# A change to a kernel

A Trainium2 kernel in Tile for eight cores. Each change is traced through the code before it is run; then its result is given, and at the end why.

## The reference

~~~python
import numpy as np
import jax
import jax.numpy as jnp
def _softmax(x, axis=-1):
    return jax.nn.softmax(x, axis=axis)
def _gelu(x):
    return jax.nn.gelu(x, approximate=True)
def _silu(x):
    return jax.nn.silu(x)
def _sigmoid(x):
    return jax.nn.sigmoid(x)
def _layernorm(x, axis=-1, eps=1e-05):
    m = jnp.mean(x, axis=axis, keepdims=True)
    v = jnp.var(x, axis=axis, keepdims=True)
    return (x - m) / jnp.sqrt(v + eps)
def _scatter_add(tgt, idx, src, axis=0):
    return tgt.at[idx].add(src)
def _segment_sum(src, seg, n):
    return jax.ops.segment_sum(src, seg, n)
kernel_name = 'mk_seq_postln_d1_jaxref_r4_0fdc2e'
def setup_float32(seed: int=0):
    np.random.seed(seed)
    _w = jnp.asarray
    def _L0_attn_setup():
        import jax, jax.numpy as jnp
        import numpy as np
        LN_EPS = 1e-05
        def _phi(x):
            return jax.nn.elu(x) + 1.0
        key = jax.random.key(0)
        ks = jax.random.split(key, 5)
        B, N, D = (4, 2048, 256)
        s = 1.0 / np.sqrt(D)
        return {'H': jax.random.normal(ks[0], (B, N, D), dtype=jnp.float32), 'W_qkv': jax.random.normal(ks[1], (3 * D, D), dtype=jnp.float32) * s, 'b_qkv': jax.random.normal(ks[2], (3 * D,), dtype=jnp.float32) * 0.01, 'W_proj': jax.random.normal(ks[3], (D, D), dtype=jnp.float32) * s, 'b_proj': jax.random.normal(ks[4], (D,), dtype=jnp.float32) * 0.01, 'gamma': jnp.ones((D,), dtype=jnp.float32), 'beta': jnp.zeros((D,), dtype=jnp.float32)}
    _L0_attn_in = _L0_attn_setup()
    def _L0_ffn_setup():
        import jax, jax.numpy as jnp
        import numpy as np
        B, S, H = (4, 512, 256)
        E = 8
        GS = 2
        NG = E // GS
        F = int(H * 4 * (2.0 / 3.0))
        key = jax.random.key(0)
        ks = jax.random.split(key, 7)
        sc_h = 1.0 / np.sqrt(H)
        sc_f = 1.0 / np.sqrt(F)
        return {'x': jax.random.normal(ks[0], (B, S, H), dtype=jnp.float32), 'Wr': jax.random.normal(ks[1], (H, E), dtype=jnp.float32) * sc_h, 'br': jnp.zeros((E,), dtype=jnp.float32), 'W_up': jax.random.normal(ks[2], (NG, H, F), dtype=jnp.float32) * sc_h, 'b_up': jax.random.normal(ks[3], (NG, F), dtype=jnp.float32) * 0.01, 'W_down': jax.random.normal(ks[4], (E, F, H), dtype=jnp.float32) * sc_f, 'b_down': jax.random.normal(ks[5], (E, H), dtype=jnp.float32) * 0.01}
    _L0_ffn_in = _L0_ffn_setup()
    _d = {'L0_attn_H': _L0_attn_in['H'], 'L0_attn_W_qkv': _L0_attn_in['W_qkv'], 'L0_attn_b_qkv': _L0_attn_in['b_qkv'], 'L0_attn_W_proj': _L0_attn_in['W_proj'], 'L0_attn_b_proj': _L0_attn_in['b_proj'], 'L0_attn_gamma': _L0_attn_in['gamma'], 'L0_attn_beta': _L0_attn_in['beta'], 'L0_ffn_Wr': _L0_ffn_in['Wr'], 'L0_ffn_br': _L0_ffn_in['br'], 'L0_ffn_W_up': _L0_ffn_in['W_up'], 'L0_ffn_b_up': _L0_ffn_in['b_up'], 'L0_ffn_W_down': _L0_ffn_in['W_down'], 'L0_ffn_b_down': _L0_ffn_in['b_down']}
    _x0 = _d['L0_attn_H']
    _d['L0_attn_H'] = jax.random.normal(jax.random.fold_in(jax.random.key(0), 1), (1, 4096, 256), dtype=_x0.dtype)
    del _x0
    return _d
def reference_float32(L0_attn_H, L0_attn_W_qkv, L0_attn_b_qkv, L0_attn_W_proj, L0_attn_b_proj, L0_attn_gamma, L0_attn_beta, L0_ffn_Wr, L0_ffn_br, L0_ffn_W_up, L0_ffn_b_up, L0_ffn_W_down, L0_ffn_b_down):
    def _L0_attn_ref(H, W_qkv, b_qkv, W_proj, b_proj, gamma, beta):
        import jax, jax.numpy as jnp
        import numpy as np
        LN_EPS = 1e-05
        def _phi(x):
            return jax.nn.elu(x) + 1.0
        B, N, D = H.shape
        num_heads = 16
        head_dim = D // num_heads
        residual = H
        qkv = jnp.einsum('bnd,ed->bne', H, W_qkv) + b_qkv
        qkv = qkv.reshape(B, N, 3, num_heads, head_dim).transpose(2, 0, 3, 1, 4)
        q, k, v = (qkv[0], qkv[1], qkv[2])
        q = _phi(q)
        k = _phi(k)
        kv = jnp.einsum('bhnd,bhnv->bhdv', k, v)
        k1 = k.sum(axis=2)
        qkv_out = jnp.einsum('bhnd,bhdv->bhnv', q, kv)
        qk1 = jnp.sum(q * k1[:, :, None, :], axis=-1, keepdims=True)
        out = qkv_out / jnp.clip(qk1, 1e-06, None)
        out = out.reshape(B, N, D)
        out = jnp.einsum('bnd,ed->bne', out, W_proj) + b_proj
        mu = out.mean(axis=-1, keepdims=True)
        var = out.var(axis=-1, keepdims=True)
        out = (out - mu) * jax.lax.rsqrt(var + LN_EPS) * gamma + beta
        return out + residual
    def _L0_ffn_ref(x, Wr, br, W_up, b_up, W_down, b_down):
        import jax, jax.numpy as jnp
        import numpy as np
        B, S, H = (4, 512, 256)
        E = 8
        GS = 2
        NG = E // GS
        F = int(H * 4 * (2.0 / 3.0))
        b, s, h = x.shape
        n_tok = b * s
        k = n_tok // E
        xf = x.reshape(n_tok, h)
        logits = xf @ Wr + br
        Sm = jax.nn.softmax(logits, axis=-1)
        G_t, idx_t = jax.lax.top_k(Sm.T, k)
        G = G_t.T
        idx = idx_t.T
        tokens = xf[idx]
        group = jnp.arange(E) // GS
        Wu = W_up[group]
        bu = b_up[group]
        mid = jax.nn.silu(jnp.einsum('keh,ehf->kef', tokens, Wu) + bu)
        out = jnp.einsum('kef,efh->keh', mid, W_down) + b_down
        y = jnp.zeros_like(xf).at[idx].add(G[..., None] * out)
        return y.reshape(b, s, h)
    x = L0_attn_H
    x = _layernorm(x + _L0_attn_ref(x, L0_attn_W_qkv, L0_attn_b_qkv, L0_attn_W_proj, L0_attn_b_proj, L0_attn_gamma, L0_attn_beta), axis=-1)
    x = _layernorm(x + _L0_ffn_ref(x, L0_ffn_Wr, L0_ffn_br, L0_ffn_W_up, L0_ffn_b_up, L0_ffn_W_down, L0_ffn_b_down), axis=-1)
    return x
_drawn_inputs = setup_float32
def setup_float32(seed=0):
    import zlib
    import numpy as np
    out = dict(_drawn_inputs(seed))
    spreads = {'L0_attn_gamma': (1.0, 0.2), 'L0_attn_beta': (0.0, 0.1), 'L0_ffn_br': (0.0, 0.1)}
    factors = {'L0_ffn_b_up': 25.214, 'L0_ffn_b_down': 8.0}
    for name, (base, spread) in spreads.items():
        noise = np.random.default_rng([zlib.crc32(name.encode()), seed]).standard_normal(out[name].shape)
        drawn = base * np.exp(spread * noise) if base else spread * noise
        out[name] = jnp.asarray(drawn.astype(out[name].dtype))
    for name, factor in factors.items():
        out[name] = (out[name] * factor).astype(out[name].dtype)
    return out
def setup_inputs():
    return {k: jnp.asarray(v).astype(jnp.bfloat16) for k, v in setup_float32(0).items()}
def reference(**inputs):
    out = reference_float32(**{k: v.astype(jnp.float32) for k, v in inputs.items()})
    return jax.tree.map(lambda v: v.astype(jnp.bfloat16), out)
~~~

## The kernel

This version passes the check below.

~~~python
import concourse.bass as bass
from concourse import mybir
from concourse.masks import make_identity
F32 = mybir.dt.float32
BF = mybir.dt.bfloat16
ACT = mybir.ActivationFunctionType
ALU = mybir.AluOpType
AX = mybir.AxisListType
GROUPS = [list(range(8))]
LN_EPS = 1e-5
F = 682
REM = 42
M = 15
GPE = 31
NR = 6
SHARED = [
    ("xa", [128, 8, 256], BF),
    ("kva", [128, 8, 34], F32),
    ("Se", [128, 8, 4], F32),
    ("ths", [128, 8], F32),
] + [(f"allo{T}", [128, 8, 256], BF) for T in range(4)]
def input_shard_spec():
    return {"L0_attn_H": (None, ("core_a", "core_b", "hbm"), None)}
def kernel(tc, ins, outs):
    with (
        tc.sbuf_pool(name="cst", bufs=1) as cst,
        tc.sbuf_pool(name="wk", bufs=4) as wk,
        tc.psum_pool(name="pst", bufs=1) as pst,
        tc.psum_pool(name="pss", bufs=2) as pss,
    ):
        shared = [cst.tile(shape, dt, name=nm) for nm, shape, dt in SHARED]
        with tc.manual_schedule():
            with tc.collective(replica_groups=GROUPS, shared_outs=[t[:] for t in shared], sems=9) as cc:
                body(tc, ins, outs, cst, wk, pst, pss, cc, shared)
def body(tc, ins, outs, cst, wk, pst, pss, cc, shared):
    xa, kva, Se, ths, *allo = shared
    nc = tc.nc
    x = ins["L0_attn_H"]
    out = outs[0]
    DV, AC, PE, PL = nc.vector, nc.scalar, nc.tensor, nc.gpsimd
    def C(shape, dt, nm):
        return cst.tile(shape, dt, name=nm)
    cnt = {"tr": 0}
    def mm(shape, dt, i):
        return pst.tile(shape, dt, name=f"mm{i}")
    def tr(shape, dt, i=None):
        if i is None:
            i = cnt["tr"] % 2
            cnt["tr"] += 1
        return pst.tile(shape, dt, name=f"tr{i}")
    def sm(shape, dt):
        return pss.tile(shape, dt, name="sm")
    wqv = ins["L0_attn_W_qkv"].rearrange("(j p) d -> p j d", p=128)
    x_sb = C([128, 4, 256], BF, "x_sb")
    nc.sync.dma_start(out=x_sb[:], in_=x[0].rearrange("(p t) d -> p t d", t=4))
    wkv_sb = C([128, 4, 256], BF, "wkv_sb")
    AC.dma_start(out=wkv_sb[:], in_=wqv[:, 2:6])
    bqz = C([128, 512], BF, "bqz")
    AC.preload_act_table_set("natural_log_exp_and_others")
    xs = C([128, 8, 256], BF, "xs")
    xv = x[0].rearrange("(a r j) d -> a j r d", a=2, r=8)
    for hh in range(4):
        nc.sync.dma_start(out=xs[32 * hh : 32 * hh + 32], in_=xv[hh % 2])
    wp_sb = C([128, 2, 256], BF, "wp_sb")
    nc.sync.dma_start(out=wp_sb[:], in_=ins["L0_attn_W_proj"].rearrange("(j p) d -> p j d", p=128))
    wq_sb = C([128, 2, 256], BF, "wq_sb")
    nc.sync.dma_start(out=wq_sb[:], in_=wqv[:, 0:2])
    bqT = C([128, 2], BF, "bqT")
    nc.sync.dma_start(out=bqT[:], in_=ins["L0_attn_b_qkv"][0:256].rearrange("(j p) -> p j", p=128))
    bpT = C([128, 2], BF, "bpT")
    nc.sync.dma_start(out=bpT[:], in_=ins["L0_attn_b_proj"].rearrange("(j p) -> p j", p=128))
    gam = C([128, 256], BF, "gam")
    nc.sync.dma_start(out=gam[:], in_=ins["L0_attn_gamma"][None, :].to_broadcast([128, 256]))
    bet = C([128, 256], BF, "bet")
    nc.sync.dma_start(out=bet[:], in_=ins["L0_attn_beta"][None, :].to_broadcast([128, 256]))
    wr_sb = C([128, 2, 8], BF, "wr_sb")
    wrv = ins["L0_ffn_Wr"].rearrange("(k p) e -> p k e", p=128)
    wr_raw = C([128, 2, 8], BF, "wr_raw")
    nc.sync.dma_start(out=wr_raw[:], in_=wrv)
    br_raw = C([1, 8], BF, "br_raw")
    nc.sync.dma_start(out=br_raw[:], in_=ins["L0_ffn_br"][None, :])
    br_sb = C([128, 8], BF, "br_sb")
    DV.memset(br_sb[:], 0.0)
    bu4 = C([4, F], BF, "bu4")
    nc.sync.dma_start(out=bu4[:], in_=ins["L0_ffn_b_up"][:, :])
    ones = C([128, 512], BF, "ones")
    DV.memset(ones[:], 1.0)
    DV.memset(bqz[:], 0.0)
    AC.dma_start(out=bqz[0:1, :], in_=ins["L0_attn_b_qkv"][None, 256:768])
    one0 = C([128, 128], BF, "one0")
    DV.memset(one0[:], 0.0)
    DV.memset(one0[0:1, :], 1.0)
    dst = C([128, NR], F32, "dst")
    for rd in range(NR):
        DV.memset(dst[:, rd : rd + 1], 16.0 ** -(rd + 1))
    epst = C([128, 1], F32, "epst")
    DV.memset(epst[:], LN_EPS)
    eps_4 = C([128, 1], F32, "eps_4")
    DV.memset(eps_4[:], 4 * LN_EPS)
    eps4 = C([128, 1], F32, "eps4")
    DV.memset(eps4[:], LN_EPS / 4)
    wur = C([128, 2, 2, 128], BF, "wur")
    DV.memset(wur[:], 0.0)
    burb = C([128, 2], BF, "burb")
    DV.memset(burb[:], 0.0)
    wT = C([128, 4, 128], BF, "wT")
    DV.memset(wT[:], 0.0)
    wdr = C([128, 3, 256], BF, "wdr")
    DV.memset(wdr[:], 0.0)
    midr = C([128, 2, 512], BF, "midr")
    DV.memset(midr[96:128, 1, :], 0.0)
    DV.memset(midr[96:104, 1, :], 1.0)
    wu = [C([128, 2, F], BF, f"wu{g}") for g in range(4)]
    wd = [C([128, 5, 2, 256], BF, f"wd{g}") for g in range(4)]
    def load_up(g):
        nc.sync.dma_start(out=wu[g][:], in_=ins["L0_ffn_W_up"][g].rearrange("(k p) f -> p k f", p=128))
        for i in range(2 if g == 3 else 1):
            r0 = REM * (g % 3 + i)
            nc.sync.dma_start(out=burb[r0 : r0 + REM, g // 3 : g // 3 + 1],
                              in_=ins["L0_ffn_b_up"][g, 640:682].rearrange("(p o) -> p o", o=1))
    def load_down(g):
        for e in range(2):
            src = ins["L0_ffn_W_down"][2 * g + e]
            nc.sync.dma_start(out=wd[g][:, :, e, :], in_=src[0:640].rearrange("(k p) d -> p k d", p=128))
            r0, j = (REM * g, e) if g < 3 else (REM * e, 2)
            nc.sync.dma_start(out=wdr[r0 : r0 + REM, j, :], in_=src[640:682])
    ident = C([128, 128], BF, "ident")
    make_identity(nc, ident[:])
    bmask = C([128, 8], F32, "bmask")
    PL.memset(bmask[:], 1.0)
    PL.affine_select(out=bmask[:], in_=bmask[:], compare_op=ALU.is_ge, fill=0.0, base=0,
                     pattern=[[-16, 8]], channel_multiplier=1)
    PL.affine_select(out=bmask[:], in_=bmask[:], compare_op=ALU.is_ge, fill=0.0, base=15,
                     pattern=[[16, 8]], channel_multiplier=-1)
    v_sb = C([128, 4, 16, 17], BF, "v_sb")
    PL.memset(v_sb[:, :, :, 16:17], 1.0)
    cm = C([128, 2, 256], BF, "cm")
    PL.memset(cm[:], -1.0 / 256)
    for j in range(2):
        blk = cm[:, j, 128 * j : 128 * j + 128]
        PL.tensor_tensor(blk, blk, ident[:], ALU.add)
    iot = C([128, M], F32, "iot")
    PL.iota(iot[:], pattern=[[1, M]], base=1, channel_multiplier=0, allow_small_or_imprecise_dtypes=True)
    Ls = [C([128, M], F32, f"L{i}") for i in range(NR)]
    PL.tensor_scalar(Ls[0][:], iot[:], 1.0 / 16, None, ALU.mult)
    lo = C([128, 1], F32, "lo0")
    PL.memset(lo[:], 0.0)
    inc = cc.remote_dma_broadcast_einops(xa[:], xs[:].rearrange("p s d -> p (s d)"), remote_sem=cc.sems[0],
                                         rearrange="R p (S t) -> S p R t")
    cc.wait_inc(cc.sems[0], inc, acquire=[xa[:]])
    wpp = C([128, 2, 2, 128], BF, "wpp")
    for j in range(2):
        PL.tensor_copy(wpp[:, j].rearrange("p t (c w) -> p t c w", c=4),
                       wp_sb[:, j, :].rearrange("p (c t w) -> p t c w", c=4, t=2))
    nbq = C([128, 2], F32, "nbq")
    PL.tensor_scalar(nbq[:], bqT[:], -1.0, None, ALU.mult)
    bq1 = C([128, 2], F32, "bq1")
    PL.tensor_scalar(bq1[:], bqT[:], 1.0, None, ALU.add)
    bqf = C([128, 2], F32, "bqf")
    PL.tensor_copy(bqf[:], bqT[:])
    sel = C([128, 3, 128], BF, "sel")
    PL.memset(sel[:], 1.0)
    for j in range(2):
        PL.affine_select(out=sel[:, j], in_=sel[:, j], compare_op=ALU.is_ge, fill=0.0, base=3 * REM * j,
                         pattern=[[1, 128]], channel_multiplier=-REM)
        PL.affine_select(out=sel[:, j], in_=sel[:, j], compare_op=ALU.is_ge, fill=0.0, base=REM - 1 - 3 * REM * j,
                         pattern=[[-1, 128]], channel_multiplier=REM)
    bet2 = C([128, 256], BF, "bet2")
    PL.tensor_scalar(bet2[:], bet[:], 0.5, None, ALU.mult)
    xb = C([128, 4, 256], F32, "xb")
    def xbeta(T):
        for u in range(2):
            sl = slice(64 * u, 64 * u + 64)
            PL.tensor_tensor(xb[sl, T, :], xa[sl, 2 * T + u, :], bet2[sl], ALU.add)
    def rstd(dst, src, n, nm):
        l = C([128, n], F32, nm)
        AC.activation(l[:], src, ACT.Ln, bias=epst[:])
        AC.activation(dst, l[:], ACT.Exp, scale=-0.5)
    def fill(ps, n):
        for _ in range(n):
            PE.matmul(ps, ones[:, 0:128], ones[:], start=True, stop=True)
    pk = [mm([128, 2, 256], F32, i) for i in range(4)]
    fill(pk[0][:].rearrange("p a b -> p (a b)"), 5)
    xT = C([128, 2, 4, 128], BF, "xT")
    wkvT = C([128, 2, 512], BF, "wkvT")
    for k in range(2):
        ps = tr([128, 4, 128], BF)
        for t in range(4):
            PE.transpose(ps[:, t, :], x_sb[:, t, k * 128 : (k + 1) * 128], ident[:])
        (DV.tensor_copy if k == 0 else AC.copy)(
            xT[:, k].rearrange("p t (c j) -> p t c j", c=4), ps[:].rearrange("p t (j c) -> p t c j", c=4))
    for k in range(2):
        ps = sm([128, 512], BF)
        for j in range(4):
            PE.transpose(ps[:, j * 128 : (j + 1) * 128], wkv_sb[:, j, k * 128 : (k + 1) * 128], ident[:])
        (DV.tensor_copy if k == 0 else AC.copy)(wkvT[:, k, :], ps[:])
    k_sb = C([128, 4, 256], BF, "k_sb")
    exs = {}
    def kvproj(t, h):
        ps = pk[2 * h + t // 2][:, t % 2, :]
        PE.matmul(ps, one0[:], bqz[:, 256 * h : 256 * h + 256], start=True, stop=False)
        for k in range(2):
            PE.matmul(ps, xT[:, k, t, :], wkvT[:, k, 256 * h : 256 * h + 256], start=False, stop=(k == 1))
    for t in range(4):
        kvproj(t, 0)
    wqT = C([128, 2, 256], BF, "wqT")
    pq = tr([128, 2, 256], BF)
    for k in range(2):
        for j in range(2):
            PE.transpose(pq[:, k, j * 128 : (j + 1) * 128], wq_sb[:, j, k * 128 : (k + 1) * 128], ident[:])
    for t in range(4):
        kvproj(t, 1)
    def kmin(t):
        mn = wk.tile([128, 256], F32, name="mn")
        DV.tensor_scalar(mn[:], pk[t // 2][:, t % 2, :], 0.0, None, ALU.min)
        exs[t] = wk.tile([128, 256], F32, name="ex")
        AC.activation(exs[t][:], mn[:], ACT.Exp)
    def vcp(t):
        AC.copy(v_sb[:, t, :, 0:16], pk[2 + t // 2][:, t % 2, :].rearrange("p (h v) -> p h v", v=16))
    def kfin(t):
        DV.scalar_tensor_tensor(k_sb[:, t, :], pk[t // 2][:, t % 2, :], 0.0, exs[t][:], ALU.max, ALU.add)
    kmin(0)
    kmin(1)
    AC.copy(wqT[:], pq[:])
    kmin(2)
    kfin(0)
    kmin(3)
    kfin(1)
    kfin(2)
    kfin(3)
    vcp(0)
    vcp(1)
    vcp(2)
    vcp(3)
    pskv = [sm([128, 8, 17], F32) for _ in range(2)]
    def kvmm(t):
        for hf in range(2):
            PE.matmul(pskv[hf][:].rearrange("p h v -> p (h v)"), k_sb[:, t, hf * 128 : hf * 128 + 128],
                      v_sb[:, t, hf * 8 : hf * 8 + 8, :].rearrange("p h v -> p (h v)"),
                      start=(t == 0), stop=(t == 3))
    qT = C([128, 2, 4, 128], BF, "qT")
    pqs = []
    for hf in range(2):
        ps = tr([128, 512], F32)
        for k in range(2):
            PE.matmul(ps[:], wqT[:, k, hf * 128 : hf * 128 + 128], xT[:, k].rearrange("p t j -> p (t j)"),
                      start=(k == 0), stop=(k == 1))
        pqs.append(ps)
    for t in range(4):
        kvmm(t)
    rq = [wk.tile([128, 512], F32, name="mnq") for _ in range(2)]
    for hf in range(2):
        exs[4 + hf] = wk.tile([128, 512], F32, name="exq")
    for hf in (1, 0):
        AC.activation(rq[hf][:], pqs[hf][:], ACT.Relu, scale=-1.0, bias=nbq[:, hf : hf + 1])
    for hf in (1, 0):
        AC.activation(exs[4 + hf][:], rq[hf][:], ACT.Exp, scale=-1.0)
    kvp = C([128, 2, 17], F32, "kvp")
    mk = C([128, 2, 8, 17], F32, "mk")
    for hf in range(2):
        DV.tensor_tensor(mk[:, hf], pskv[hf][:], bmask[:].unsqueeze(2).to_broadcast([128, 8, 17]), ALU.mult)
    DV.tensor_reduce(kvp[:], mk[:].rearrange("p a h v -> p a v h"), AX.X, ALU.add)
    xbeta(0)
    inc = cc.remote_dma_broadcast_einops(kva[:], kvp[:].rearrange("p a b -> p (a b)"), remote_sem=cc.sems[1],
                                         repeat="R p f -> S p R f")
    cc.wait_inc(cc.sems[1], inc, acquire=[kva[:]])
    for g in range(4):
        PL.memset(wu[g][0:1, 0, 0:1], 0.0)
    for g in range(4):
        load_up(g)
    for lo_, hi_, e0 in ((0, 3, 0), (3, 6, 1)):
        PL.tensor_copy(wr_sb[:, :, lo_:hi_], wr_raw[:, :, e0:6:2])
        PL.tensor_copy(br_sb[0:1, lo_:hi_], br_raw[:, e0:6:2])
    PL.tensor_copy(wr_sb[:, :, 6:8], wr_raw[:, :, 6:8])
    PL.tensor_copy(br_sb[0:1, 6:8], br_raw[:, 6:8])
    for j in (2,):
        PL.affine_select(out=sel[:, j], in_=sel[:, j], compare_op=ALU.is_ge, fill=0.0, base=3 * REM * j,
                         pattern=[[1, 128]], channel_multiplier=-REM)
        PL.affine_select(out=sel[:, j], in_=sel[:, j], compare_op=ALU.is_ge, fill=0.0, base=REM - 1 - 3 * REM * j,
                         pattern=[[-1, 128]], channel_multiplier=REM)
    PL.tensor_copy(sel[:, 2, 96:104], ident[:, 0:8])
    for i in range(2):
        nc.sync.dma_start(out=wdr[96 + 3 * i : 99 + 3 * i, 2, :], in_=ins["L0_ffn_b_down"][0:6].rearrange("(g e) d -> e g d", e=2)[i])
    nc.sync.dma_start(out=wdr[102:104, 2, :], in_=ins["L0_ffn_b_down"][6:8])
    for g in range(4):
        load_down(g)
    for hf in (1, 0):
        DV.scalar_tensor_tensor(qT[:, hf].rearrange("p t j -> p (t j)"), pqs[hf][:], bq1[:, hf : hf + 1], exs[4 + hf][:],
                                ALU.add, ALU.max)
    wpT = C([128, 2, 2, 256], BF, "wpT")
    psw = mm([128, 2, 256], F32, 0)
    for t2 in range(2):
        for j in range(2):
            PE.matmul(psw[:, t2, :], wpp[:, j, t2, :], cm[:, j, :], start=(j == 0), stop=(j == 1))
    AC.copy(wpT[:, :, 0, :], psw[:])
    bpc = C([1, 2, 256], BF, "bpc")
    psb = mm([1, 256], F32, 1)
    for j in range(2):
        PE.matmul(psb[:], bpT[:, j : j + 1], cm[:, j, :], start=(j == 0), stop=(j == 1))
    AC.copy(bpc[:, 0, :], psb[:])
    PL.tensor_tensor(wpT[:, :, 1, :], wpT[:, :, 0, :], gam[:].unsqueeze(1).to_broadcast([128, 2, 256]), ALU.mult)
    PL.tensor_tensor(bpc[:, 1, :], bpc[:, 0, :], gam[0:1, :], ALU.mult)
    for T in range(1, 4):
        xbeta(T)
    for g in range(4):
        for i in range(2 if g == 3 else 1):
            c0 = REM * (g % 3 + i)
            PL.tensor_copy(wur[:, :, g // 3, c0 : c0 + REM], wu[g][:, :, 640:682])
    bur = C([128, 2], F32, "bur")
    PL.tensor_copy(bur[:], burb[:])
    psu = mm([128, 5, 4], BF, 2)
    for ft in range(5):
        PE.transpose(psu[:, ft, :], bu4[:, ft * 128 : ft * 128 + 128], ident[0:4, 0:4])
    bup = C([128, 5, 4], F32, "bup")
    AC.copy(bup[:], psu[:])
    pp = [mm([128, 2, 256], F32, i) for i in range(4)]
    fill(pp[3][:].rearrange("p a b -> p (a b)"), 9)
    kvs = C([128, 34], F32, "kvs")
    DV.tensor_reduce(kvs[:], kva[:].rearrange("p r f -> p f r"), AX.X, ALU.add)
    kvb = C([128, 2, 17, 8], BF, "kvb")
    DV.tensor_tensor(kvb[:], kvs[:].rearrange("p (a v) -> p a v", a=2).unsqueeze(3).to_broadcast([128, 2, 17, 8]),
                     bmask[:].unsqueeze(1).unsqueeze(2).to_broadcast([128, 2, 17, 8]), ALU.mult)
    o_sb = C([128, 4, 4, 16, 4], BF, "o_sb")
    pden = sm([128, 4, 16], F32)
    pnum = []
    for t in range(4):
        for hf in range(2):
            PE.matmul(pden[:, t, hf * 8 : hf * 8 + 8], qT[:, hf, t, :], kvb[:, hf, 16, :], start=True, stop=True)
    for hf in range(2):
        ps = tr([128, 4, 16, 8], F32)
        for t in range(4):
            PE.matmul(ps[:, t], qT[:, hf, t, :], kvb[:, hf, 0:16, :], start=True, stop=True)
        nb = C([128, 4, 16, 8], BF, f"num{hf}")
        AC.copy(nb[:], ps[:])
        pnum.append(nb)
    for T in range(4):
        PE.matmul(pp[T][:].rearrange("p a b -> p (a b)"), ones[0:1, 0:128], bpc[0:1].rearrange("p a b -> p (a b)"),
                  start=True, stop=False)
    dn = C([128, 4, 16], F32, "dn")
    DV.tensor_scalar(dn[:], pden[:], 1e-6, None, ALU.max)
    rc = C([128, 4, 16], BF, "rc")
    with nc.allow_low_precision("attention outputs are rounded to bf16 next"):
        DV.reciprocal(rc[:], dn[:])
    oT = C([128, 2, 16, 32], BF, "oT")
    def omul(T):
        hs = 4 * (T % 2)
        DV.tensor_tensor(o_sb[:, T], pnum[T // 2][:, :, :, hs : hs + 4],
                         rc[:, :, 4 * T : 4 * T + 4].unsqueeze(2).to_broadcast([128, 4, 16, 4]), ALU.mult)
    def otr(T):
        DV.transpose(oT[:, :, 4 * T : 4 * T + 4].rearrange("p t h j -> p h t j"),
                     o_sb[:, T].rearrange("p (t2 t1) v h -> p h t2 (t1 v)", t1=2))
    x1b = C([128, 4, 256], BF, "x1b")
    x1f = C([128, 4, 256], F32, "x1f")
    sc = C([128, 4, 256], F32, "sc")
    ss = C([128, 4], F32, "ss")
    s2 = C([128, 4], F32, "s2")
    sums = C([128, 4], F32, "sums")
    mean = C([128, 4], F32, "mean")
    msq = C([128, 4], F32, "msq")
    bia = C([128, 4], F32, "bia")
    rs1 = C([128, 4], F32, "rs1")
    rs2 = C([128, 4], F32, "rs2")
    lv = C([128, 8], F32, "lv")
    x1T = C([128, 2, 4, 128], BF, "x1T")
    def proj(T):
        for t2 in range(2):
            PE.matmul(pp[T][:].rearrange("p a b -> p (a b)"), oT[:, t2, 4 * T : 4 * T + 4, :].rearrange("p h j -> p (h j)"),
                      wpT[:, t2].rearrange("p a b -> p (a b)"), start=False, stop=(t2 == 1))
        jk = wk.tile([128, 256], F32, name="jk")
        AC.activation(jk[:], pp[T][:, 0, :], ACT.Square, scale=1.0 / 16, accum_out=ss[:, T : T + 1])
    def rs1f(a, b):
        AC.activation(lv[:, a:b], ss[:, a:b], ACT.Ln, scale=4.0, bias=eps_4[:])
        AC.activation(rs1[:, a:b], lv[:, a:b], ACT.Exp, scale=-0.5)
    def mean_of(T):
        return mv1[:, T, 0:1] if T < 2 else mean[:, T : T + 1]
    def ln2(T):
        DV.tensor_scalar(x1b[:, T, :], sc[:, T, :], mean_of(T), rs2[:, T : T + 1], ALU.subtract, ALU.mult)
    def xtr(P):
        ps = tr([128, 2, 2, 128], BF)
        for i in range(2):
            for k in range(2):
                PE.transpose(ps[:, k, i, :], x1b[:, 2 * P + i, k * 128 : k * 128 + 128], ident[:])
        return ps
    psl = sm([128, 4, 8], F32)
    def logits(T):
        PE.matmul(psl[:, T, :], one0[:], br_sb[:], start=True, stop=False)
        for k in range(2):
            PE.matmul(psl[:, T, :], x1T[:, k, T, :], wr_sb[:, k, :], start=False, stop=(k == 1))
    def ln1d(T):
        c = slice(T, T + 1)
        DV.scalar_tensor_tensor(sc[:, T, :], pp[T][:, 1, :], rs1[:, c], xb[:, T, :], ALU.mult, ALU.add,
                                accum_out=sums[:, c] if T > 1 else None)
    def ln1a(T):
        jk = wk.tile([128, 256], F32, name="jk")
        AC.activation(jk[:], sc[:, T, :], ACT.Square, scale=1.0 / 16, accum_out=s2[:, T : T + 1])
    mv1 = C([128, 2, 2], F32, "mv1")
    def bn1(T):
        st = wk.tile([128, 6], F32, name="st")
        DV.bn_stats(st[:], sc[:, T, :])
        return st
    def lnexp(dst, src, bias, lv_):
        AC.activation(lv_, src, ACT.Ln, bias=bias)
        AC.activation(dst, lv_, ACT.Exp, scale=-0.5)
    fl = sm([128, 512], F32)
    omul(0)
    omul(1)
    otr(0)
    omul(2)
    otr(1)
    omul(3)
    otr(2)
    otr(3)
    proj(0)
    rs1f(0, 1)
    proj(1)
    rs1f(1, 2)
    proj(2)
    proj(3)
    rs1f(2, 4)
    fill(fl[:], 10)
    ln1d(0)
    st0 = bn1(0)
    ln1d(1)
    st1 = bn1(1)
    DV.bn_aggr(mv1[:, 0, :], st0[:])
    DV.bn_aggr(mv1[:, 1, :], st1[:])
    lnexp(rs2[:, 0:2], mv1[:, :, 1], eps4[:], lv[:, 4:6])
    ln1d(2)
    ln1d(3)
    ln1a(2)
    ln1a(3)
    c = slice(2, 4)
    PL.tensor_scalar(mean[:, c], sums[:, c], 1.0 / 256, None, ALU.mult)
    PL.tensor_tensor(msq[:, c], mean[:, c], mean[:, c], ALU.mult)
    PL.tensor_scalar(bia[:, c], msq[:, c], -1.0, LN_EPS / 4, ALU.mult, ALU.add)
    ln2(0)
    ln2(1)
    px = xtr(0)
    DV.tensor_copy(x1T[:, :, 0:2], px[:])
    for T in (2, 3):
        AC.activation(lv[:, 4 + T : 5 + T], s2[:, T : T + 1], ACT.Ln, bias=bia[:, T : T + 1])
    AC.activation(rs2[:, 2:4], lv[:, 6:8], ACT.Exp, scale=-0.5)
    AC.preload_act_table_set("silu_and_others")
    ln2(2)
    ln2(3)
    x1Th = [[x1T[:, k, 2 * P : 2 * P + 2].rearrange("p t j -> p (t j)") for k in range(2)] for P in range(2)]
    first = [mm([128, 512], F32, i) for i in range(4)]
    def up_half(ft, P):
        for k in range(2):
            PE.matmul(first[ft][:, 256 * P : 256 * P + 256], wu[0][:, k, ft * 128 : ft * 128 + 128], x1Th[P][k],
                      start=(k == 0), stop=(k == 1))
    mid = [C([128, 5, 512], BF, f"mid{g}") for g in range(4)]
    def silu_half(ft, P):
        AC.activation(mid[0][:, ft, 256 * P : 256 * P + 256], first[ft][:, 256 * P : 256 * P + 256], ACT.Silu,
                      bias=bup[:, ft, 0:1])
    for ft in range(3):
        up_half(ft, 0)
        silu_half(ft, 0)
    px = xtr(1)
    DV.tensor_copy(x1T[:, :, 2:4], px[:])
    up_half(3, 0)
    logits(0)
    logits(1)
    logits(2)
    logits(3)
    for ft in range(4):
        up_half(ft, 1)
    for T in range(4):
        PL.tensor_scalar(x1f[:, T, :], sc[:, T, :], mean_of(T), rs2[:, T : T + 1], ALU.subtract, ALU.mult)
    mx = C([128, 4], F32, "mx")
    DV.tensor_reduce(mx[:], psl[:], AX.X, ALU.max)
    lg = C([128, 4, 8], F32, "lg")
    DV.tensor_tensor(lg[:], psl[:], mx[:].unsqueeze(2).to_broadcast([128, 4, 8]), ALU.subtract)
    th = C([128, 4, 8], F32, "th")
    AC.activation(th[:], lg[:], ACT.Tanh, scale=0.5)
    silu_half(3, 0)
    for ft in range(4):
        silu_half(ft, 1)
    om = C([128, 4, 8], F32, "om")
    DV.tensor_scalar(om[:], th[:], -1.0, 1.0, ALU.mult, ALU.add)
    ro = C([128, 4, 8], F32, "ro")
    DV.reciprocal(ro[:], om[:])
    el = C([128, 4, 8], F32, "el")
    DV.scalar_tensor_tensor(el[:], th[:], 1.0, ro[:], ALU.add, ALU.mult)
    smx = C([128, 4], F32, "smx")
    DV.tensor_reduce(smx[:], el[:], AX.X, ALU.add)
    rcp = C([128, 4], F32, "rcp")
    DV.reciprocal(rcp[:], smx[:])
    S = C([128, 8, 4], F32, "S")
    DV.tensor_tensor(S[:].rearrange("p e t -> p t e"), el[:], rcp[:].unsqueeze(2).to_broadcast([128, 4, 8]), ALU.mult)
    inc = cc.remote_dma_broadcast_einops(Se[:], S[:].rearrange("p e t -> p (e t)"), remote_sem=cc.sems[2],
                                         rearrange="R p (S t) -> S p R t")
    cc.wait_inc(cc.sems[2], inc, acquire=[Se[:]])
    Sf = Se[:].rearrange("p r t -> p (r t)")
    state = {"lo": lo, "nd": lo}
    def cmp_round(rd):
        cmp = wk.tile([128, M, 32], BF, name="cmp")
        DV.scalar_tensor_tensor(cmp[:], Ls[rd][:].unsqueeze(2).to_broadcast([128, M, 32]), state["nd"][:],
                                Sf.unsqueeze(1).to_broadcast([128, M, 32]), ALU.add, ALU.is_le)
        if rd:
            next_lo(rd)
        cnt = wk.tile([128, M], BF, name="cnt")
        with nc.allow_low_precision("counts up to 32 are exact in bf16"):
            DV.tensor_reduce(cnt[:], cmp[:], AX.X, ALU.add)
        state["cnt"] = cnt
        if rd < NR - 1:
            PL.tensor_scalar(Ls[rd + 1][:], iot[:], 16.0 ** -(rd + 2), state["lo"][:], ALU.mult, ALU.add)
    def next_lo(rd):
        lo2 = C([128, 1], F32, f"lo{rd}")
        DV.tensor_tensor(lo2[:], state["nd"][:], state["lo"][:], ALU.add)
        state["lo"] = lo2
    def pe_round(rd):
        psc = sm([128, M], F32)
        PE.matmul(psc[:], ones[:, 0:128], state["cnt"][:], start=True, stop=True)
        ge = wk.tile([128, M], F32, name="ge")
        nd = C([128, 1], F32, f"nd{rd}")
        DV.scalar_tensor_tensor(ge[:], psc[:], 511.5, dst[:, rd : rd + 1].to_broadcast([128, M]), ALU.is_ge, ALU.mult,
                                accum_out=nd[:])
        state["nd"] = nd
        if rd < NR - 1:
            cmp_round(rd + 1)
        else:
            next_lo(NR)
    x1Tf = [x1T[:, k].rearrange("p t j -> p (t j)") for k in range(2)]
    ring = [4, 5, 0, 1, 2, 3]
    def bank(shape):
        i = ring.pop(0)
        return i, (tr(shape, F32, i - 4) if i >= 4 else mm(shape, F32, i))
    def up(lhs, dst, bias, spare=False):
        i, ps = (None, sm([128, 512], F32)) if spare else bank([128, 512])
        for k in range(2):
            PE.matmul(ps[:], lhs[k], x1Tf[k], start=(k == 0), stop=(k == 1))
        AC.activation(dst, ps[: dst.shape[0]], ACT.Silu, bias=bias)
        if not spare:
            ring.append(i)
    ups = []
    for g in range(4):
        for ft in range(5):
            ups.append(([wu[g][:, k, ft * 128 : ft * 128 + 128] for k in range(2)], mid[g][:, ft, :], bup[:, ft, g : g + 1]))
        if g in (0, 3):
            p = g // 3
            ups.append(([wur[:, k, p, :] for k in range(2)], midr[: 128 - 32 * p, p, :], bur[: 128 - 32 * p, p : p + 1]))
    held = {}
    def down(T, g, n0, n1):
        if n0 == 0:
            held[T, g] = bank([128, 2, 256])
        pf = held[T, g][1][:].rearrange("p a b -> p (a b)")
        for ft in range(n0, n1):
            PE.matmul(pf, mid[g][:, ft, T * 128 : T * 128 + 128], wd[g][:, ft].rearrange("p a b -> p (a b)"),
                      start=(ft == 0), stop=(ft == 4))
    plan = []
    def addu(a, b):
        for i in range(a, b):
            plan.append(lambda i=i: up(*ups[i], spare=(i == 6)))
    def addd(T, g):
        for n in (0, 2, 4):
            plan.append(lambda n=n: down(T, g, n, min(n + 2, 5)))
    addu(4, 11)
    addd(0, 0)
    addu(11, 14)
    addd(1, 0)
    addu(14, 17)
    addd(0, 1)
    addu(17, 22)
    addd(0, 2)
    addd(1, 1)
    addd(0, 3)
    place = {5: 0, 9: 1, 13: 2, 17: 3, 21: 4, 25: 5}
    cmp_round(0)
    wgt = C([128, 4, 8], F32, "wgt")
    wgtb = C([128, 4, 8], BF, "wgtb")
    mvf = C([128, 4, 2], F32, "mvf")
    rsf = C([128, 4], F32, "rsf")
    acc = [[C([128, 256], F32, f"acc{T}{e}") for e in range(2)] for T in range(4)]
    yb = [C([128, 256], F32, f"yb{T}") for T in range(4)]
    x2o = [C([128, 256], BF, f"x2o{T}") for T in range(4)]
    ov = out[0].rearrange("(t hh r j) d -> t hh j r d", t=4, hh=4, r=8)
    def comb(T, g, e, src, dst=None):
        dst = acc[T][e] if dst is None else dst
        slot = 3 * e + g if g < 3 else 6 + e
        w = wgt[:, T, slot : slot + 1]
        ps = held[T, g][1][:, e, :]
        if src is None:
            DV.tensor_scalar(dst[:], ps, w, None, ALU.mult)
        else:
            DV.scalar_tensor_tensor(dst[:], ps, w, src, ALU.mult, ALU.add)
    pin = [[C([128, 256], F32, f"pin{T}{e}") for e in range(2)] for T in range(4)]
    def scale(T, g):
        for e in range(2):
            slot = 3 * e + g
            t = wk.tile([128, 256], F32, name=f"pt{e}")
            dst = pin[T][e] if g == 0 else t
            AC.activation(dst[:], held[T, g][1][:, e, :], ACT.Identity, scale=wgt[:, T, slot : slot + 1])
            if g == 0 and e == 0:
                PL.tensor_tensor(dst[:], dst[:], x1f[:, T, :], ALU.add)
            elif g == 1:
                PL.tensor_tensor(pin[T][e][:], pin[T][e][:], t[:], ALU.add)
        ring.append(held.pop((T, g))[0])
    def addy(T):
        if T < 3:
            PL.tensor_tensor(pin[T][1][:], pin[T][1][:], yb[T][:], ALU.add)
        else:
            PL.tensor_tensor(yb[T][:], yb[T][:], x1f[:, T, :], ALU.add)
    def combine(T, g):
        for e in range(2):
            if T in (0, 3) and g == 0:
                src = ((x1f[:, 0, :] if T == 0 else yb[3][:]), None)[e]
            else:
                src = (pin[T] if T in (1, 2) and g == 3 - T else acc[T])[e][:]
            comb(T, g, e, src)
        ring.append(held.pop((T, g))[0])
    midw = C([128, 3, 512], BF, "midw")
    wTf = wT[:].rearrange("p t j -> p (t j)")
    def rem_gate(j):
        ps = sm([128, 512], F32)
        PE.matmul(ps[:], sel[:, j], wTf, start=True, stop=True)
        wb = C([128, 512], BF, f"wb{j}")
        AC.copy(wb[:], ps[:])
        DV.tensor_tensor(midw[:, j], midr[:, j // 2], wb[:], ALU.mult)
    def rem_down(T):
        ps = sm([128, 256], F32)
        for j in range(3):
            PE.matmul(ps[:], midw[:, j, T * 128 : T * 128 + 128], wdr[:, j], start=(j == 0), stop=(j == 2))
        AC.copy(yb[T][:], ps[:])
    def stats(T):
        st = wk.tile([128, 6], F32, name="stf")
        DV.bn_stats(st[:], acc[T][0][:])
        DV.bn_aggr(mvf[:, T, :], st[:])
        rstd(rsf[:, T : T + 1], mvf[:, T, 1:2], 1, f"lf{T}")
    nbf = C([128, 4], F32, "nbf")
    def send(T, p0, p1, i):
        inc = cc.remote_dma_broadcast_einops(allo[T][p0:p1], x2o[T][p0:p1], remote_sem=cc.sems[i], repeat="R p f -> S p R f")
        cc.wait_inc(cc.sems[i], inc, acquire=[allo[T][p0:p1]])
    def write(T, hh, eng):
        eng.dma_start(out=ov[T, hh], in_=allo[T][32 * hh : 32 * hh + 32])
    def finish(T):
        if T < 3:
            DV.scalar_tensor_tensor(nbf[:, T : T + 1], mvf[:, T, 0:1], -1.0, rsf[:, T : T + 1], ALU.mult, ALU.mult)
            AC.activation(x2o[T][:], acc[T][0][:], ACT.Identity, scale=rsf[:, T : T + 1], bias=nbf[:, T : T + 1])
            send(T, 0, 128, 4 + T)
            for hh in range(4):
                write(T, hh, nc.sync)
        else:
            DV.tensor_scalar(x2o[T][:], acc[T][0][:], mvf[:, T, 0:1], rsf[:, T : T + 1], ALU.subtract, ALU.mult)
            send(T, 0, 64, 7)
            send(T, 64, 128, 8)
            write(T, 0, nc.sync)
            write(T, 1, nc.sync)
            write(T, 2, AC)
            write(T, 3, nc.sync)
    def merge(T):
        DV.tensor_tensor(acc[T][0][:], acc[T][0][:], acc[T][1][:], ALU.add)
    def gates():
        inc = cc.remote_dma_broadcast_einops(ths[:].unsqueeze(2), state["lo"][:], remote_sem=cc.sems[3], repeat="R p f -> S p R f")
        cc.wait_inc(cc.sems[3], inc, acquire=[ths[:]])
        keep = C([128, 8, 4], F32, "keep")
        DV.tensor_tensor(keep[:], S[:], ths[:].unsqueeze(2).to_broadcast([128, 8, 4]), ALU.is_ge)
        DV.tensor_tensor(wgtb[:].rearrange("p t e -> p e t"), keep[:], S[:], ALU.mult)
        DV.tensor_tensor(wgt[:].rearrange("p t e -> p e t"), keep[:], S[:], ALU.mult)
    def gates_pe():
        psw = sm([8, 4, 128], BF)
        for T in range(4):
            PE.transpose(psw[:, T, :], wgtb[:, T, :], ident[:])
        AC.copy(wT[0:8], psw[:])
        AC.preload_act_table_set("natural_log_exp_and_others")
    hooks = {
        6: [lambda: pe_round(0)],
        10: [lambda: pe_round(1)],
        14: [lambda: pe_round(2)],
        18: [lambda: pe_round(3)],
        22: [lambda: pe_round(4)],
        27: [lambda: pe_round(5), gates],
        GPE: [gates_pe, lambda: combine(0, 0), lambda: combine(0, 1)],
        GPE + 3: [lambda: rem_gate(0), lambda: rem_gate(1), lambda: combine(0, 2)],
        35: [lambda: rem_gate(2), lambda: scale(1, 0), lambda: scale(1, 1)],
    }
    for i, q in enumerate(plan):
        q()
        for h in hooks.get(i, []):
            h()
    down(1, 2, 0, 5)
    rem_down(0)
    rem_down(1)
    combine(0, 3)
    addy(1)
    down(1, 3, 0, 5)
    merge(0)
    DV.tensor_tensor(acc[0][0][:], acc[0][0][:], yb[0][:], ALU.add)
    stats(0)
    down(2, 0, 0, 5)
    rem_down(3)
    addy(3)
    combine(1, 2)
    finish(0)
    scale(2, 0)
    rem_down(2)
    addy(2)
    down(2, 1, 0, 5)
    combine(1, 3)
    merge(1)
    stats(1)
    down(2, 2, 0, 5)
    combine(2, 1)
    finish(1)
    down(2, 3, 0, 5)
    down(3, 0, 0, 5)
    combine(2, 2)
    down(3, 1, 0, 5)
    combine(2, 3)
    merge(2)
    stats(2)
    down(3, 2, 0, 5)
    i, ps = bank([128, 2, 256])
    held[3, 3] = (i, ps)
    for e in range(2):
        for ft in range(5):
            PE.matmul(ps[:, e, :], mid[3][:, ft, 384:512], wd[3][:, ft, e, :], start=(ft == 0), stop=(ft == 4))
    combine(3, 0)
    finish(2)
    combine(3, 1)
    merge(3)
    for g in (2, 3):
        for e in range(2):
            comb(3, g, e, acc[3][0][:], acc[3][0])
    stats(3)
    finish(3)
~~~

## The check

Each version is built for the chip and then run in the instruction-level simulator with its race detector on. The run must end, and the outputs must be finite and agree with the reference within bounds. A version can fail by a data race, a semaphore race, a deadlock, NaN or inf, wrong values, a read of memory that it has not written, or a refusal by the build. The simulator fills memory that was never written with NaN and refuses most reads of bytes that still belong to an earlier tile. Tile gives a tile its slot at its first write; tiles of one tag take their slots in the order in which the code first writes them, while other ready work may be reordered; a deadlock over slots is found when the kernel is built. The race detector takes semaphore waits and drains, with what follows from them, as order. Queue order serves between TensorE's matmuls and transposes, except in the row-tile case below; on another engine it does not order a compute instruction's write after an earlier compute instruction's read, whatever the distance. It also counts as data races, when nothing orders them, two engines on one PSUM bank and 32-partition quadrant, reads included; two matmuls from different row tiles of one tiling mode into one bank and quadrant; and two Pool instructions in which different Q7 cores both read or both write the same 16 partitions, the cores being counted from each operand's start partition. A wait on an engine's compute instruction covers its earlier compute instructions. Most reads of SBUF or PSUM bytes last written under another tensor's name are refused, padding included.

## Change 1, to the kernel above

~~~diff
--- before.py
+++ after.py
@@ -548,6 +548,13 @@
         for ft in range(n0, n1):
             PE.matmul(pf, mid[g][:, ft, T * 128 : T * 128 + 128], wd[g][:, ft].rearrange("p a b -> p (a b)"),
                       start=(ft == 0), stop=(ft == 4))
+    def downs(T, g):
+        pf = []
+        for e in range(2):
+            pf.append(sm([128, 256], F32) if g == 3 else bank([128, 256])[1])
+            for ft in range(5):
+                PE.matmul(pf[e][:], mid[g][:, ft, T * 128 : T * 128 + 128], wd[g][:, ft, e, :], start=(ft == 0), stop=(ft == 4))
+        held[T, g] = None, pf
     plan = []
     def addu(a, b):
         for i in range(a, b):
@@ -579,7 +586,8 @@
         dst = acc[T][e] if dst is None else dst
         slot = 3 * e + g if g < 3 else 6 + e
         w = wgt[:, T, slot : slot + 1]
-        ps = held[T, g][1][:, e, :]
+        ps = held[T, g][1]
+        ps = ps[e][:] if isinstance(ps, list) else ps[:, e, :]
         if src is None:
             DV.tensor_scalar(dst[:], ps, w, None, ALU.mult)
         else:
@@ -592,12 +600,12 @@
             dst = pin[T][e] if g == 0 else t
             AC.activation(dst[:], held[T, g][1][:, e, :], ACT.Identity, scale=wgt[:, T, slot : slot + 1])
             if g == 0 and e == 0:
-                PL.tensor_tensor(dst[:], dst[:], x1f[:, T, :], ALU.add)
+                PL.tensor_tensor(dst[:], dst[:], (yb[T] if T > 1 else x1f[:, T, :])[:], ALU.add)
             elif g == 1:
                 PL.tensor_tensor(pin[T][e][:], pin[T][e][:], t[:], ALU.add)
         ring.append(held.pop((T, g))[0])
     def addy(T):
-        if T < 3:
+        if T < 2:
             PL.tensor_tensor(pin[T][1][:], pin[T][1][:], yb[T][:], ALU.add)
         else:
             PL.tensor_tensor(yb[T][:], yb[T][:], x1f[:, T, :], ALU.add)
@@ -634,20 +642,11 @@
     def write(T, hh, eng):
         eng.dma_start(out=ov[T, hh], in_=allo[T][32 * hh : 32 * hh + 32])
     def finish(T):
-        if T < 3:
-            DV.scalar_tensor_tensor(nbf[:, T : T + 1], mvf[:, T, 0:1], -1.0, rsf[:, T : T + 1], ALU.mult, ALU.mult)
-            AC.activation(x2o[T][:], acc[T][0][:], ACT.Identity, scale=rsf[:, T : T + 1], bias=nbf[:, T : T + 1])
-            send(T, 0, 128, 4 + T)
-            for hh in range(4):
-                write(T, hh, nc.sync)
-        else:
-            DV.tensor_scalar(x2o[T][:], acc[T][0][:], mvf[:, T, 0:1], rsf[:, T : T + 1], ALU.subtract, ALU.mult)
-            send(T, 0, 64, 7)
-            send(T, 64, 128, 8)
-            write(T, 0, nc.sync)
-            write(T, 1, nc.sync)
-            write(T, 2, AC)
-            write(T, 3, nc.sync)
+        PL.tensor_scalar(nbf[:, T : T + 1], mvf[:, T, 0:1], rsf[:, T : T + 1], -1.0, ALU.mult, ALU.mult)
+        AC.activation(x2o[T][:], acc[T][0][:], ACT.Identity, scale=rsf[:, T : T + 1], bias=nbf[:, T : T + 1])
+        send(T, 0, 128, 4 + T)
+        for hh in range(4):
+            write(T, hh, nc.sync)
     def merge(T):
         DV.tensor_tensor(acc[T][0][:], acc[T][0][:], acc[T][1][:], ALU.add)
     def gates():
@@ -662,7 +661,6 @@
         for T in range(4):
             PE.transpose(psw[:, T, :], wgtb[:, T, :], ident[:])
         AC.copy(wT[0:8], psw[:])
-        AC.preload_act_table_set("natural_log_exp_and_others")
     hooks = {
         6: [lambda: pe_round(0)],
         10: [lambda: pe_round(1)],
@@ -681,6 +679,7 @@
     down(1, 2, 0, 5)
     rem_down(0)
     rem_down(1)
+    AC.preload_act_table_set("natural_log_exp_and_others")
     combine(0, 3)
     addy(1)
     down(1, 3, 0, 5)
@@ -688,13 +687,13 @@
     DV.tensor_tensor(acc[0][0][:], acc[0][0][:], yb[0][:], ALU.add)
     stats(0)
     down(2, 0, 0, 5)
+    rem_down(2)
+    addy(2)
     rem_down(3)
     addy(3)
     combine(1, 2)
     finish(0)
     scale(2, 0)
-    rem_down(2)
-    addy(2)
     down(2, 1, 0, 5)
     combine(1, 3)
     merge(1)
@@ -707,20 +706,33 @@
     combine(2, 2)
     down(3, 1, 0, 5)
     combine(2, 3)
+    scale(3, 0)
     merge(2)
     stats(2)
-    down(3, 2, 0, 5)
-    i, ps = bank([128, 2, 256])
-    held[3, 3] = (i, ps)
+    downs(3, 2)
+    downs(3, 3)
     for e in range(2):
-        for ft in range(5):
-            PE.matmul(ps[:, e, :], mid[3][:, ft, 384:512], wd[3][:, ft, e, :], start=(ft == 0), stop=(ft == 4))
-    combine(3, 0)
+        comb(3, 1, e, pin[3][e][:])
     finish(2)
-    combine(3, 1)
     merge(3)
-    for g in (2, 3):
-        for e in range(2):
-            comb(3, g, e, acc[3][0][:], acc[3][0])
-    stats(3)
-    finish(3)
+    for g, e in ((2, 0), (2, 1), (3, 0)):
+        comb(3, g, e, acc[3][0][:], acc[3][0])
+    sm3 = C([128, 4], F32, "sm3")
+    DV.scalar_tensor_tensor(acc[3][0][:], held[3, 3][1][1][:], wgt[:, 3, 7:8], acc[3][0][:], ALU.mult, ALU.add,
+                            accum_out=sm3[:, 0:1])
+    jk = wk.tile([128, 256], F32, name="jk")
+    AC.activation(jk[:], acc[3][0][:], ACT.Square, scale=1.0 / 16, accum_out=sm3[:, 3:4])
+    mn, nm, bi = sm3[:, 1:2], sm3[:, 2:3], C([128, 1], F32, "bi3")
+    DV.tensor_scalar(mn, sm3[:, 0:1], 1.0 / 256, None, ALU.mult)
+    DV.tensor_scalar(nm, sm3[:, 0:1], -1.0 / 256, None, ALU.mult)
+    xc = C([128, 256], BF, "xc")
+    DV.scalar_tensor_tensor(bi[:], nm, mn, epst[:], ALU.mult, ALU.add)
+    DV.tensor_scalar(xc[:], acc[3][0][:], mn, None, ALU.subtract)
+    lf = C([128, 1], F32, "lf")
+    AC.activation(lf[:], sm3[:, 3:4], ACT.Ln, bias=bi[:])
+    AC.activation(rsf[:, 3:4], lf[:], ACT.Exp, scale=-0.5)
+    DV.tensor_scalar(x2o[3][:], xc[:], rsf[:, 3:4], None, ALU.mult)
+    send(3, 0, 64, 7)
+    send(3, 64, 128, 8)
+    for hh in range(4):
+        write(3, hh, (nc.sync, AC)[hh % 2])
~~~

### Trace

1. The hunks, in order.
- `downs(T, g)` is new: per e, one `[128, 256]` F32 PSUM tile (tag `sm` for g=3, otherwise a `bank` from `ring`), five matmuls, and `held[T, g] = None, pf`.
- `comb` accepts a list.
- `scale` adds `yb[T]` for T>1; `addy` adds into `pin` only for T<2.
- `finish` loses its T=3 branch, and its `nbf` product moves from `DV` to `PL`.
- The `natural_log_exp_and_others` preload moves from `gates_pe` to after `rem_down(1)`.
- `rem_down(2)` and `addy(2)` move before `rem_down(3)`.
- The T=3 tail is rewritten: `scale(3, 0)`, two `downs`, a one-pass variance, new tiles `sm3`, `bi3`, `xc`, `lf`, a seventh `jk`, and writes alternating sync/AC.

2. Does `ring` hold two banks when `downs(3, 2)` pops? It starts as [4,5,0,1,2,3].
- Six non-spare ups in `addu(4, 11)` rotate it back to the start. down(0,0) takes 4.
- Ups 11-13 give [2,3,5,0,1]; (1,0) takes 2. Ups 14-16 give [1,3,5,0]; (0,1) takes 1. Five ups give [0,3,5]; (0,2) takes 0 and (1,1) takes 3.
- The hook at 31 returns 4 and 1, giving [5,4,1]; (0,3) takes 5. The hook at 34 returns 0; the hook at 35 returns 2 and 3: [4,1,0,2,3].
- down(1,2) takes 4, +5, (1,3) takes 1, (2,0) takes 0, +4, +0, (2,1) takes 2, +1, (2,2) takes 3, +2: [5,4,0,1,2].
- (2,3) takes 5 and (3,0) takes 4, +3, (3,1) takes 0, +5, then `scale(3, 0)` +4: [1,2,3,5,4].
- `downs(3, 2)` pops 1 and 2. Their last holders (1,3) and (2,1) were read by `combine(1, 3)` and `combine(2, 1)`, both emitted earlier. Neither is popped again, so never appending them costs nothing.

3. Do the two `sm` tiles of `downs(3, 3)` block? `pss` has two buffers. Their predecessors are rem_down(2) and rem_down(3), each read only by `AC.copy(yb[T][:], ps[:])`, emitted much earlier. The moved rem_down(2) follows rem_down(0) in its slot, whose copy precedes it on AC. AC reaches that copy before `stats(0)`, so PE does not depend on anything behind it.

4. PSUM accumulation and bank conflicts: each `downs` tile has its own bank, so `start=(ft == 0)` clears no other open group. The Trainium skill's PSUM page says a first matmul clears bits over the whole 2 KiB bank on its quadrants; e=0 and e=1 lie in different banks, so that clearing cannot reach the other group. DV reads (3,1) in bank 0 and AC reads (3,0) in bank 4 while PE writes banks 1, 2 and the `sm` pair. No shared bank is left.

5. `comb` and `held` types: down(3,1) stores (i, tile), giving `ps[:, e, :]`. `downs` stores a list, giving `ps[e][:]`. `scale(3, 0)` meets a tile, because (3,0) came from `down`. `held[3, 3][1][1]` is the e=1 tile, and slot 6+1=7 matches `wgt[:, 3, 7:8]`. The types agree.

6. Are the sums still complete?
- T=1: `scale(1, 0)` adds x1f to pin[1][0], and `addy(1)` adds yb[1] to pin[1][1]. Unchanged. `x1f[:, T, :][:]` slices an AP as `wqv[:, 2:6]` does.
- T=2: `addy(2)` makes yb[2]+x1f, emitted before `scale(2, 0)`, which puts it in pin[2][0]; pin[2][1] holds only the scaled product. combine(2,1) starts from pin, since g == 3 − T, then (2,2), (2,3), merge. Each term enters once.
- T=3: pin[3][0] gets yb[3]+x1f, the two combs of g=1 start from `pin[3][e]` into `acc[3][e]`, then merge, then (2,0), (2,1), (3,0) and the fused (3,1). Eight experts, remainder and residual each appear once.

7. `PL.tensor_scalar(nbf..., mvf, rsf, -1.0, mult, mult)`: all SBUF F32, with a pointer scalar and an immediate. Pool has no PSUM operand here, and all start at partition 0, so each Q7 core stays on its own partitions. The value is −mean·rstd, the same bias as before. Could Pool stall in a circle? `nbf` waits for AC's Exp in `stats(T)`, which waits for DV's bn_aggr; the AC activation and then `send` follow it. Every edge runs backwards in emission.

8. `scale(3, 0)` sits on Pool behind finish(1)'s send, and DV's comb(3,1,0) waits for it. Even if the `wait_inc` of send(1) were held on Pool, it needs every core's send(1), and that depends only on work emitted before it and banks already popped. finish(2)'s Pool product comes after the pin[3] add, and its inputs come from stats(2), emitted before comb(3,1). No cycle.

9. Activation tables: between the old and new preload points AC runs `copy` and `Identity`. The skill's ScalarE page says cheap functions such as copy and identity sit in every set. Those ops therefore work under the silu set, and the last Silu (ups 21, plan 26) precedes plan 31. The first Ln, in `stats(0)`, follows the moved preload. `Square` in the tail runs under the natural-log set, as the earlier `proj` did.

10. The T=3 statistics: is the variance algebra right?
- accum_out gives the sum in `sm3[:, 0:1]`, as ln1d's sums do with op1=add. AC's Square at scale 1/16 accumulates E[x²] in column 3.
- `bi` = nm·mn + eps = eps − mean². Ln(E[x²] + bi) is the log of variance plus eps, and Exp(−0.5·) gives rstd. `xc` = acc − mean in bf16, and x2o = xc·rsf. Two bf16 roundings cost roughly one extra half-ulp.
- F32 cancellation is harmless with a mean small next to the spread.
- Column 0 is written by DV before its readers, column 3 by AC before Ln, columns 1 and 2 by DV before use. The writes touch disjoint bytes, and no unwritten column is read.

11. Legality of the fused op: in0 PSUM, in1 SBUF, out aliasing in1 at equal addresses, one PSUM tensor input. The earlier combs alias acc the same way, and ln1d uses accum_out with a PSUM in0. The bf16 outputs carry no accumulation.

12. Is space left? Raw bytes per partition before: shared 21728, loads through `bu4` to 35484, constants and weights to 77740, through `xb` 84164, through `mk` 94604, through `oT` 104972, through `mv1` 117436, `mid` to 137916, routing to 139020, acc/yb/x2o/pin to 161548, midw and wb to 167692, small ones 167852. `wk` is 4 × 10314 = 41256, total 209108. Rounding small tiles to 32 bytes adds about 1300: about 210400. The change adds 32+32+512+32 and drops one `lf3` (32), giving about 210976 against about 212,800 usable. `jk` reuses its tag, so the total fits by about 2 KB.

13. The writes: `send(3, 0, 64, 7)` and `send(3, 64, 128, 8)` each acquire their own half. hh=0,1 read partitions 0-63 and hh=2,3 read 64-127, all after both waits. Semaphore 7 now gates sync and AC. Could a second engine miss the wait? The earlier version already had AC (hh=2) and sync (hh=3) behind semaphore 8, the same relation through `acquire`. Indices 4-8 are each used once. The four `ov[3, hh]` regions are distinct.

14. Forecast: no fault was found. The riskiest new accesses are the two `downs(3, 2)` banks and Pool's add of yb[2] in `scale(2, 0)`. The first closes on `ring` holding [1,2,3,5,4] after `scale(3, 0)`; the second closes on `addy(2)` now preceding `scale(2, 0)`. What remains open is the thin SBUF margin. A pass is expected.

Verdict before the run: it passes the check (chance of passing: 88 in 100).

### Result

The version passed the check.

## Why change 1 passed

A near version gave wrong values:

~~~text
AssertionError: relative error 3.172821e-02 > 2e-2
assert 0.03172821433139124 < 0.02
~~~

From that version to this one (the hunks that bear on the fault; 9 others are left out):

~~~diff
--- before.py
+++ after.py
@@ -714,7 +717,7 @@
     merge(3)
     for g, e in ((2, 0), (2, 1), (3, 0)):
-        comb(3, g, e, acc[3][0][:])
+        comb(3, g, e, acc[3][0][:], acc[3][0])
     sm3 = C([128, 4], F32, "sm3")
-    DV.scalar_tensor_tensor(acc[3][0][:], held[3, 3][1][:, 1, :], wgt[:, 3, 7:8], acc[3][0][:], ALU.mult, ALU.add,
+    DV.scalar_tensor_tensor(acc[3][0][:], held[3, 3][1][1][:], wgt[:, 3, 7:8], acc[3][0][:], ALU.mult, ALU.add,
                             accum_out=sm3[:, 0:1])
     jk = wk.tile([128, 256], F32, name="jk")
~~~

The easiest place to lose a term is the single-chain tail of T=3. `comb` defaults its output with `dst = acc[T][e] if dst is None else dst`. After `merge(3)` only `acc[3][0]` is read again, so each later product must be written there.

The passing version keeps `comb(3, g, e, acc[3][0][:], acc[3][0])`. The calls (2,0), (2,1) and (3,0) then extend one sum, which the fused operation with `wgt[:, 3, 7:8]` finishes.

The near version drops the fifth argument. Its (2,0) and (3,0) still write `acc[3][0]`, because e is 0. Its (2,1) writes `acc[3][0]` plus the product of slot 3·1+2 = 5 into `acc[3][1]`, which nothing reads afterwards. The first 640 of the 682 hidden columns of expert 5 (2g+e) are therefore missing from the T=3 tokens, a quarter of each core's tokens; its last 42 columns and its bias still come in through `yb[3]`. Everything stays finite and ordered, which fits the message: relative error 3.172821e-02 over 2e-2, with no race.

The other differing line printed only changes how the e=1 product of (3,3) is indexed, from one tile's second half to a tile of its own, so it drops no term. The deciding rule comes from the code: the default destination follows e.

On a chip. No chip run of this version is shown, and a pass in the simulator leaves that open.

The trace in hindsight. The forecast was right. Step 6 decided it, by counting every expert, remainder and residual once for T=3. It lists "then (2,0), (2,1), (3,0)" without quoting the destination `acc[3][0]`, the argument on which that count depends; step 5 checked only `comb`'s types and slot.

Step 13 is false in "all after both waits": `cc.wait_inc` as called here executes nothing, and hh=0,1 wait only for slot 7's count, while hh=2,3 wait for slot 8's. Its conclusion stands.

Recounted and right: the ring ending [1,2,3,5,4], and the raw 209108 bytes with growth of 576. The result settles the SBUF margin.

To carry over. When a tail folds several expert products into one accumulator, check each call's destination as well as its source, above all where a helper's default destination depends on the loop index.
